# A change to a kernel

A Trainium2 kernel in raw Bass. Each change is traced through the code before it is run; then its result is given, and at the end why.

## The inputs

From the reference program:

~~~python
kernel_name = 'mk_seq_preln_d1_jaxref_r8_c4ad2c'
~~~

The reference program's inputs, by name, type and shape:

~~~text
L0_attn_x: float32 [8, 512, 128]
L0_attn_Wq: float32 [128, 16, 64]
L0_attn_bq: float32 [16, 64]
L0_attn_Wk: float32 [128, 16, 64]
L0_attn_bk: float32 [16, 64]
L0_attn_Wv: float32 [128, 16, 64]
L0_attn_bv: float32 [16, 64]
L0_attn_Wo: float32 [16, 64, 128]
L0_attn_bo: float32 [128]
L0_attn_gamma: float32 [128]
L0_attn_beta: float32 [128]
L0_ffn_router_w: float32 [64, 128]
L0_ffn_e_bias: float32 [64]
L0_ffn_Wg: float32 [64, 128, 64]
L0_ffn_Wu: float32 [64, 128, 64]
L0_ffn_Wd: float32 [64, 64, 128]
L0_ffn_SWg: float32 [128, 128]
L0_ffn_SWu: float32 [128, 128]
L0_ffn_SWd: float32 [128, 128]
~~~

## The kernel

This version passes the check below. Parts that the changes do not touch are left out, as marked.

~~~python
from contextlib import ExitStack
import concourse.bass as bass
from concourse import mybir
P = 128
F32 = mybir.dt.float32
F16 = mybir.dt.float16
BF16 = mybir.dt.bfloat16
ALU = mybir.AluOpType
ACT = mybir.ActivationFunctionType
AX = mybir.AxisListType
B, S, D = 8, 512, 128
H, K = 16, 64
HP = H // 2
PAIRS = B * HP
QT = S // P
TOK = B * S
NT = TOK // P
E, G, TOPG, TOPK = 64, 8, 4, 8
EG = E // G
EP = E // 2
TILES = EP + 1
ROUTE_SCALE = 2.5
LN_EPS, POST_EPS = 1e-5, 1e-3
ROW_SCALE = 1024.0
EXP_SHIFT = 5.0
Q1, Q2, K1, K2 = range(4)
ZQH, ZQL, ZKH, ZKL = range(4)
UNROLL = HP
FIRST, LAST = 4, 60
def layer(nc, x, Wq, bq, Wk, bk, Wv, bv, Wo, bo, gamma, beta, router_w, e_bias,
          Wg, Wu, Wd, SWg, SWu, SWd, out):
    with ExitStack() as ctx:
        def sem(name):
            return ctx.enter_context(nc.semaphore(name))
        ARENA = 53120
        arena = ctx.enter_context(nc.sbuf_tensor("arena", [P, ARENA], F32))
        top = [0]
        def take(words, at=None):
            if at is None:
                at = top[0]
                top[0] += words
                assert top[0] <= ARENA, top[0]
            return arena[:, at:at + words]
        def f16(ap):
            return ap.bitcast(F16)
        xn = take(NT * D).rearrange("p (t d) -> p t d", t=NT)
# ... lines 47 to 49 left out
        ident = take(P)
# ... lines 51 to 56 left out
        w_hi, w_lo = (f16(take(TILES * 3 * P // 2)).rearrange("p (t k n) -> p t k n", t=TILES, k=3) for _ in range(2))
# ... lines 58 to 87 left out
        def tiles4(ap):
            return ap.rearrange("p (t d) -> p t d", t=QT)
        dead = (B - 1) * S // 2
        top[0] = xT_hi_at
        xin, x2 = [tiles4(take(S))], [tiles4(take(S))]
        ya = tiles4(take(S))
        bn, mean_var = tiles4(take(QT * 6)), tiles4(take(QT * 2))
        veps, rstd, total, share = (take(QT) for _ in range(4))
        tri = take(G * G)
        assert top[0] <= xT_hi_at + dead
        top[0] = xT_lo_at
        xf = tiles4(take(S))
        fT_hi, fT_lo = ([f16(take(S // 2))] for _ in range(2))
        coefT = [take(S)[0:E, :]]
        scores = tiles4(take(QT * E))
        assert top[0] <= xT_lo_at + dead
        top[0] = wqkv_at
        work1, work2, work3, work4 = (take(QT * E) for _ in range(4))
        sfc = tiles4(take(QT * E))
        assert top[0] <= wqkv_at + 4 * (H * K // 2)
        top[0] = stack_at
        xin.append(tiles4(take(S)))
        x2.append(tiles4(take(S)))
        for ring in (fT_hi, fT_lo):
            ring.append(f16(take(S // 2)))
        coefT.append(take(S)[0:E, :])
        coef_b = take(4 * S).rearrange("p (r q) -> p r q", r=4)
        silu_g = take(3 * S).rearrange("p (r q) -> p r q", r=3)
        prod = take(2 * S).rearrange("p (r q) -> p r q", r=2)
        hid = take(6 * S).rearrange("p (r q) -> p r q", r=6)
        hid_hi, hid_lo = (f16(take(6 * S // 2)).rearrange("p (r q) -> p r q", r=6) for _ in range(2))
        ysb = take(S)
        bank = [ctx.enter_context(nc.psum_tensor(f"bank{i}", [P, 1024], F32)) for i in range(4)]
        ps_st = [bank[0], bank[1]]
        ps8 = [bank[i // 2][:, (i % 2) * 512:(i % 2) * 512 + 512] for i in range(8)]
        ps_max = ps8[4]
        ps_ctx = ps8[5]
        ps_proj = ps8[6]
        ps_turn = ps8[7]
        in_x0 = sem("in_x0")
        in_x = sem("in_x")
        in_qk = sem("in_qk")
        in_rest = sem("in_rest")
        w_in = [sem("w_in0"), sem("w_in1")]
        w_hi_done = sem("w_hi_done")
        w_split = sem("w_split")
        dve_step = sem("dve_step")
        act_step = sem("act_step")
        bv_spread = sem("bv_spread")
# ... lines 137 to 158 left out
        scores_t = sem("scores_t")
# ... lines 160 to 175 left out
        tr_c_hi = sem("tr_c_hi")
        tr_c_lo = sem("tr_c_lo")
        logits = sem("logits")
        sigm = sem("sigm")
        coef = sem("coef")
        sfc_done = sem("sfc_done")
        coef_t = sem("coef_t")
        coef_sb = sem("coef_sb")
        route_step = sem("route_step")
        coef_in = [sem(f"coef_in{i}") for i in range(4)]
        tri_done = sem("tri_done")
        g_ps = sem("g_ps")
        u_ps = sem("u_ps")
        silu_done = sem("silu_done")
        prod_done = sem("prod_done")
        hid_done = sem("hid_done")
        hid_hi_done = sem("hid_hi_done")
        hid_lo_done = sem("hid_lo_done")
        down_done = sem("down_done")
        y_copied = sem("y_copied")
        y_back = sem("y_back")
        out_ready = sem("out_ready")
        out_sent = sem("out_sent")
        def bank_c(m):
            return ps_max if isinstance(m, int) and m == 0 else ps_turn
        def block_0_at(p, s):
            if not isinstance(p, int) or p < LAST:
                return range(0)
            slot = (p - LAST) * 4 + s
            return range(slot + 1, slot + 2) if slot < 16 else range(slot * 3 - 31, min(slot * 3 - 28, C_PARTS))
        def wait(eng, s, value):
            if isinstance(value, int) and value <= 0:
                return
            eng.wait_ge(s, value)
        def upto(value, most):
            return min(value, most) if isinstance(value, int) else value
        def valid(pair, off=0):
            return not isinstance(pair, int) or 0 <= pair + off < PAIRS
        def steps(run, eng):
            for p in range(-3, FIRST):
                run(p, p % UNROLL, p // HP)
            with eng.Fori(0, (LAST - FIRST) // UNROLL) as i:
                for u in range(UNROLL):
                    run(i * UNROLL + (FIRST + u), (FIRST + u) % UNROLL, i + (FIRST + u) // HP)
            for p in range(LAST, PAIRS + 3):
                run(p, p % UNROLL, p // HP)
        def batch_of(u, batch, off):
            return (u + off) % HP, batch + (u + off) // HP
        def blocks(eng, run):
            run(0, 0, False)
            with eng.Fori(0, B // 2 - 1) as i:
                run(i * 2 + 1, 1, False)
                run(i * 2 + 2, 0, False)
            run(B - 1, 1, True)
        block = ctx.enter_context(nc.Block())
        @block.sync
        def _(sp):
            xv = x.rearrange("b (t p) d -> p (b t) d", p=P)
            def vector(dst, src, done):
                with nc.allow_non_contiguous_dma(reason="small vectors"):
                    sp.dma_start(dst, src.rearrange("h k -> (h k)").rearrange("(n p) -> p n", p=P)).then_inc(done, 16)
# ... lines 237 to 251 left out
            def run(p, u, batch):
                t = p + 3
                if valid(t):
                    wait(sp, scores_t, 4 * p)
                    if u % 4 == 0 and (not isinstance(p, int) or p == 0):
                        half, b = (1, batch) if u == 0 else (0, batch + 1)
                        if isinstance(p, int):
                            sp.wait_ge(tr_a_lo, 1)
                        else:
                            sp.wait_ge(v_proj, p)
                        for dst, src in zip(xT_of[half], (xT_hi, xT_lo)):
                            src = src[:, b * S:(b + 1) * S] if isinstance(b, int) else src[:, bass.ds(b * S, S)]
                            sp.dma_start(dst, src).then_inc(x_of[half], 16)
                    r, z, odd = (u + 3) % 4, (u + 3) % 2, (u + 3) % 2
                    sp.wait_ge(qk_lo, 2 * t + 2)
                    for h in range(2):
                        a = flat[h * K:(h + 1) * K, z, :, :]
                        high, low = stack[0:K, r, h, :, :], stack[K:P, r, h, :, :]
                        sp.dma_start(high[:, Q1:Q2 + 1, :], a[:, ZQH:ZQH + 1, :].broadcast_to([K, 2, S])).then_inc(stacked[odd], 16)
                        sp.dma_start(high[:, K1:K2 + 1, :], a[:, ZKH:ZKL + 1, :]).then_inc(stacked[odd], 16)
                        sp.dma_start(low[:, Q1:K1 + 1:2, :], a[:, ZQL:ZKH + 1, :]).then_inc(stacked[odd], 16)
                w = p + 2
                if u % 2 == 0 and (not isinstance(w, int) or 0 <= w < PAIRS):
                    v, vb = batch_of(u, batch, 2)
                    tile, r = vb * (HP // 2) + v // 2 + 1, (v // 2 + 1) % 2
                    wait(sp, w_split, tile - 1)
                    j = tile - 1
                    e2 = slice(2 * j, 2 * j + 2) if isinstance(j, int) else bass.ds(j * 2, 2)
                    for n, src in enumerate((Wg, Wu)):
                        sp.dma_start(w_raw[:, r, n, :].rearrange("p (e i) -> p e i", e=2),
                                     src[e2].rearrange("e h i -> h e i")).then_inc(w_in[r], 16)
                    sp.dma_start(w_raw[:, r, 2, :], Wd[e2].rearrange("e i h -> (e i) h")).then_inc(w_in[r], 16)
            steps(run, sp)
            xv = x.rearrange("b (t p) d -> b p t d", p=P)
            ov = out.rearrange("b (t p) d -> b p t d", p=P)
            def rows(n):
                return slice(n, n + 1) if isinstance(n, int) else bass.ds(n, 1)
            def load_x(m, r):
                sp.dma_start(xin[r], xv[rows(m)].rearrange("o p t d -> p (o t) d")).then_inc(x_in[r], 16)
            def send(n, r):
                sp.wait_ge(out_ready, n + 1)
                sp.dma_start(ov[rows(n)].rearrange("o p t d -> p (o t) d"), x2[r]).then_inc(out_sent, 16)
            def run_block(n, r, last):
                for k in range(1, TILES):
                    if k == 1:
                        sp.wait_ge(coef_sb, n + 1)
                    if k > 4 or not isinstance(n, int) or n > 0:
                        sp.wait_ge(hid_done, n * TILES + (k - 4 + 1 if k > 4 else k - 5 + 1))
                    sp.dma_start(coef_b[:, (k - 1) % 4, :],
                                 coefT[r][2 * k - 2:2 * k, :].unsqueeze(1).broadcast_to([2, E, S])).then_inc(coef_in[(k - 1) % 4], 16)
                    if k == 1 and not last:
                        load_x(n + 1, 1 - r)
                    if k == 7 and (not isinstance(n, int) or n > 0):
                        send(n - 1, 1 - r)
            sp.wait_ge(scores_t, 4 * LAST)
            load_x(0, 0)
            blocks(sp, run_block)
            send(B - 1, (B - 1) % 2)
            sp.wait_ge(out_sent, 16 * B)
        @block.gpsimd
        def _(pool):
            pool.memset(ident, 0.0).then_inc(pool_const, 1)
            pool.wait_ge(pool_const, 1)
            pool.affine_select(out=ident, in_=ident, compare_op=ALU.not_equal, fill=1.0, base=0,
# ... lines 316 to 321 left out
            def deviations(tiles, counted):
                pool.wait_ge(dve_step, counted)
                pool.tensor_tensor(stat[:, 1, tiles], stat[:, 6, tiles], half_pow_a[:, tiles], ALU.pow).then_inc(a_rstd, 1)
            deviations(slice(0, QT), A_VAR0)
            pool.wait_ge(in_rest, 8 * 16)
            for n in range(HP):
                pool.tensor_copy(bv_rows[:, n, :], bv_c[:, n:n + 1].broadcast_to([P, P])).then_inc(bv_spread, 1)
            deviations(slice(QT, NT), A_VAR1)
            pool.wait_ge(a_rstd, 2)
# ... lines 331 to 334 left out
                last.then_inc(a_norm_pool, 1)
            def route(m, r, k):
                if k == 1 and isinstance(m, int) and m == 0:
                    pool.wait_ge(scores_t, 4 * LAST)
                    pool.memset(tri, 1.0).then_inc(tri_done, 1)
                    pool.wait_ge(tri_done, 1)
                    pool.affine_select(out=tri.rearrange("p (g h) -> p g h", g=G), in_=tri.rearrange("p (g h) -> p g h", g=G),
                                       compare_op=ALU.is_gt, fill=0.0, base=0, pattern=[[1, G], [-1, G]],
                                       channel_multiplier=0).then_inc(tri_done, 1)
                if k in (3, 8):
                    pool.wait_ge(c_var, m * 2 + (1 if k == 3 else 2))
                    pool.tensor_tensor(rstd, veps, half_pow, ALU.pow).then_inc(rstd_done, 1)
                if k == 14:
                    pool.wait_ge(sigm, m + 1)
                    pool.tensor_tensor(sfc, scores, ebias_b.unsqueeze(1).broadcast_to([P, QT, E]),
                                       ALU.add).then_inc(sfc_done, 1)
                if k == 2:
                    count = m // 2 + 1 if isinstance(m, int) else block_i[0] + 2
                    pool.wait_ge(x_in[r], count * 16)
                    pool.tensor_tensor(xin[r], xin[r],
                                       beta_b.unsqueeze(1).broadcast_to([P, QT, D]), ALU.add).then_inc(xbeta, 1)
            def run(p, u, batch):
                def lo(s):
                    pool.wait_ge(exp_done, 4 * p + s + 1)
                    if s == 0:
                        wait(pool, ctx_ps, 4 * (p - 2) + 4)
                    pool.tensor_tensor(num_lo[:, u % 2, s, :, :], num[:, u % 2, s, :, :],
                                       num_hi[:, u % 2, s, :, :, 1], ALU.subtract).then_inc(lo_pool, 1)
                if valid(p):
                    for s in range(4):
                        lo(s)
                for s in range(4):
                    for k in block_0_at(p, s):
                        route(0, 0, k)
            steps(run, pool)
            def tile(t, r):
                pool.wait_ge(hid_hi_done, t + 1)
                wait(pool, down_done, t - 5)
                pool.tensor_tensor(hid_lo[:, r, :], hid[:, r, :], hid_hi[:, r, :],
                                   ALU.subtract).then_inc(hid_lo_done, 1)
            block_i = [None]
            def run_block(n, r, last):
                for k in range(1, TILES if last else TILES + 1):
                    tile(n * TILES + k, (r * TILES + k) % 6)
                    if not last:
                        route(n + 1, 1 - r, k)
            tile(0, 0)
            run_block(0, 0, False)
            with pool.Fori(0, B // 2 - 1) as i:
                block_i[0] = i
                run_block(i * 2 + 1, 1, False)
                run_block(i * 2 + 2, 0, False)
            run_block(B - 1, 1, True)
        @block.scalar
        def _(act):
            n_act = [0]
            def step(ins):
                ins.then_inc(act_step, 1)
                n_act[0] += 1
# ... lines 394 to 403 left out
            def hi_block(n):
                act.wait_ge(tr_a, n + 1)
                nc.scalar.activation(xT_hi[:, n * S:(n + 1) * S], ps8[n % 4], ACT.Copy).then_inc(tr_a_hi, 1)
            def rest_of_a(p, s):
                if (p, s) == (-2, 2):
                    act.wait_ge(in_rest, 8 * 16)
                    step(nc.scalar.activation(wv_hi, raw_v.rearrange("p (n c) -> p n c", n=HP), ACT.Copy))
                    step(nc.scalar.activation(wo_hi, raw_o.rearrange("p (n c) -> p n c", n=HP), ACT.Copy))
                    act.wait_ge(router_t, 1)
                    step(nc.scalar.activation(router_hi, ps8[5][:, 0:E], ACT.Copy))
                    assert n_act[0] == ACT_REST
                if (p, s) in TURN_AT:
                    for n in TURN_AT[p, s]:
                        hi_block(n)
            hi_block(0)
            def route(m, r, k):
                if k == 11:
                    act.wait_ge(tr_c, m + 1)
                    nc.scalar.activation(fT_hi[r], bank_c(m), ACT.Copy).then_inc(tr_c_hi, 1)
                if k == 14:
                    act.wait_ge(logits, m + 1)
                    nc.scalar.activation(scores, bank_c(m)[:, 0:QT * E].rearrange("p (t e) -> p t e", t=QT), ACT.Sigmoid).then_inc(sigm, 1)
                if k == 30:
                    act.wait_ge(coef_t, m + 1)
                    nc.scalar.activation(coefT[r], bank_c(m)[0:E, :], ACT.Copy).then_inc(coef_sb, 1)
            def run(p, u, batch):
                t = p + 3
                def hi(which, n):
                    act.wait_ge(qk_proj, 2 * t + which + 1)
                    if which == 0 and (not isinstance(t, int) or t >= 2):
                        act.wait_ge(max_scores, 8 * (t - 2) + 1)
                    bias = (bq8, bk_c)[which]
                    nc.scalar.activation(flat[:, (u + 3) % 2, (ZQH, ZKH)[which], :], ps_proj, ACT.Identity,
                                         bias=bias[:, n:n + 1]).then_inc(qk_hi, 1)
                for s in range(4):
                    if valid(p):
                        act.wait_ge(scores_t, 4 * p + s + 1)
                        if s == 0:
                            wait(act, ctx_ps, 4 * (p - 2) + 4)
                        if isinstance(p, int) and p == 0 and s == 0:
                            act.wait_ge(dve_step, A_DONE)
                        nc.scalar.activation(num[:, u % 2, s, :, :],
                                             ps_st[s % 2][:, :].rearrange("p (h q) -> p h q", h=2),
                                             ACT.Exp).then_inc(exp_done, 1)
                    if s == 2 and valid(p, 1):
                        act.wait_ge(maxrow_ps, p + 1 + 1)
                        nc.scalar.activation(stack[K:K + 2, (u + 1) % 4, :, Q2, :],
                                             ps_turn[K:K + 2, :].unsqueeze(1).broadcast_to([2, 2, S]),
                                             ACT.Copy).then_inc(maxrow, 1)
                    if valid(p, -1):
                        h, q0 = s // 2, 2 * (s % 2)
                        act.wait_ge(rden_done, 4 * (p - 1) + s + 1)
                        if s == 0:
                            wait(act, ctx_t, p - 3 + 1)
                        for q in range(2):
                            last = nc.scalar.activation(ctxn[:, (u + 1) % 2, q0 + q, h * K:(h + 1) * K],
                                                        ps_ctx[:, q * P:q * P + K], ACT.Copy,
                                                        scale=rden[:, s % 2, q:q + 1])
                        last.then_inc(ctx_done, 1)
                    if s == 0 and valid(t):
                        hi(0, batch_of(u, batch, 3)[0])
                    if s == 1 and valid(t):
                        hi(1, batch_of(u, batch, 3)[0])
                    if s == 2 and valid(p):
                        act.wait_ge(v_proj, p + 1)
                        wait(act, ctx_ps, 4 * (p - 2) + 4)
                        nc.scalar.activation(v_hi[:, u % 2, :, :, 0:K],
                                             ps_proj.rearrange("p (t h c) -> p t h c", t=QT, h=2),
                                             ACT.Copy).then_inc(v_hi_done, 1)
                    if s == 0 and valid(p, -2):
                        act.wait_ge(ctx_t, p - 2 + 1)
                        wait(act, y_ps, p - 4 + 1)
                        nc.scalar.activation(ctxT_hi[:, u % 2, :], ps_turn, ACT.Copy).then_inc(ctx_hi, 1)
                    if isinstance(p, int) and p < 0:
                        rest_of_a(p, s)
                    for k in block_0_at(p, s):
                        route(0, 0, k)
            steps(run, act)
            def silu(t, r):
                act.wait_ge(g_ps, t + 1)
                wait(act, prod_done, t - 2)
                nc.scalar.activation(silu_g[:, r % 3, :], ps8[r % 3], ACT.Silu).then_inc(silu_done, 1)
            def hid_hi_tile(t, r):
                act.wait_ge(hid_done, t + 1)
                wait(act, down_done, t - 5)
                nc.scalar.activation(hid_hi[:, r, :], hid[:, r, :], ACT.Copy).then_inc(hid_hi_done, 1)
            def take_sum(n):
                act.wait_ge(down_done, (n + 1) * TILES)
                nc.scalar.activation(ysb, ps8[6], ACT.Copy).then_inc(y_copied, 1)
            def run_block(n, r, last):
                for k in range(1, TILES if last else TILES + 1):
                    silu(n * TILES + k, (r * TILES + k) % 6)
                    hid_hi_tile(n * TILES + (k - 1), (r * TILES + k - 1) % 6)
                    if k == 2 and (not isinstance(n, int) or n > 0):
                        take_sum(n - 1)
                    if not last:
                        route(n + 1, 1 - r, k)
                if last:
                    hid_hi_tile(n * TILES + (TILES - 1), (r * TILES + TILES - 1) % 6)
            silu(0, 0)
            blocks(act, run_block)
            take_sum(B - 1)
        @block.vector
        def _(dve):
            n_step = [0]
            def step(ins):
                ins.then_inc(dve_step, 1)
                n_step[0] += 1
                dve.wait_ge(dve_step, n_step[0])
            def step_no_wait(ins):
                ins.then_inc(dve_step, 1)
                n_step[0] += 1
            stats_a = take(NT * 6, numlo_at).rearrange("p (t k) -> p t k", k=6)
            def statistics(t0, t1):
                for t in range(t0, t1):
                    step_no_wait(nc.vector.bn_stats(stats_a[:, t, :], xn[:, t, :]))
            def variance(t0, t1, expected):
                dve.wait_ge(dve_step, n_step[0])
                m0, m1, c0, c1 = (stats_a[:, t0:t1, i] for i in (1, 4, 2, 5))
                st = stat[:, :, t0:t1]
                step_no_wait(nc.vector.tensor_tensor(st[:, 2, :], m0, m1, ALU.add))
                step_no_wait(nc.vector.tensor_tensor(st[:, 3, :], m0, m1, ALU.subtract))
                step(nc.vector.tensor_tensor(st[:, 4, :], c0, c1, ALU.add))
                step_no_wait(nc.vector.tensor_scalar(st[:, 0, :], st[:, 2, :], 0.5, None, ALU.mult))
# ... lines 528 to 543 left out
            def weights_lo(dst, hi_, raw, scale=1.0):
                step_no_wait(nc.vector.scalar_tensor_tensor(
                    out=dst, in0=raw.rearrange("p (n c) -> p n c", n=HP), scalar=scale, in1=hi_,
                    op0=ALU.mult, op1=ALU.subtract))
# ... lines 548 to 551 left out
            def lo_block(n):
                dve.wait_ge(tr_a_hi, n + 1)
                nc.vector.tensor_tensor(xT_lo[:, n * S:(n + 1) * S], ps8[n % 4], xT_hi[:, n * S:(n + 1) * S],
                                        ALU.subtract).then_inc(tr_a_lo, 1)
# ... lines 556 to 580 left out
            def route(m, r, k):
                counted = [ROUTE_AT.get(k, 0)]
                def own(ins):
                    ins.then_inc(route_step, 1)
                    counted[0] += 1
                def settled():
                    dve.wait_ge(route_step, m * ROUTE_STEPS + counted[0])
                def then(ins):
                    own(ins)
                    settled()
                def all_tiles(row):
                    return row.unsqueeze(1).broadcast_to([P, QT, row.shape[1]])
# ... lines 593 to 663 left out
                if k == 21:
                    settled()
                    if isinstance(m, int) and m == 0:
                        dve.wait_ge(tri_done, 2)
                    then(nc.vector.tensor_tensor(taken, taken, all_tiles(tri), ALU.mult))
                    own(nc.vector.tensor_tensor(work3, work3, work4, ALU.max))
# ... lines 670 to 685 left out
                    settled()
                if k == 26:
                    then(nc.vector.tensor_scalar(work3, work3, -2.0e38, None, ALU.is_lt))
                    own(nc.vector.tensor_tensor(sfc, scores, taken, ALU.mult))
                if k == 27:
                    settled()
                    then(nc.vector.tensor_reduce(total, sfc, AX.X, ALU.add))
                    then(nc.vector.tensor_scalar(total, total, 1e-20, 1 / ROUTE_SCALE, ALU.add, ALU.mult))
                    own(nc.vector.reciprocal(share, total))
                if k == 28:
                    settled()
                    nc.vector.tensor_tensor(sfc, sfc, share.unsqueeze(2).broadcast_to([P, QT, E]), ALU.mult).then_inc(coef, 1)
                assert counted[0] == ROUTE_AT.get(k, 0) + ROUTE_COUNT.get(k, 0), k
            def run(p, u, batch):
                t = p + 3
                def row_max(s, h):
                    pair, q, up = p + 1 + (s + 2) // 4, (s + 2) % 4, u + 1 + (s + 2) // 4
                    if not valid(pair):
                        return
                    dve.wait_ge(max_scores, 8 * pair + 2 * q + h + 1)
                    if q == 0 and h == 0:
                        wait(dve, negmax_done, pair - 1)
                    nc.vector.tensor_reduce(rmax[:, up % 2, q, h:h + 1], ps_max, AX.X, ALU.max).then_inc(max_done, 1)
                    if q == 3 and h == 1:
                        dve.wait_ge(max_done, 8 * pair + 8)
                        wait(dve, maxrow_ps, pair - 1)
                        nc.vector.tensor_scalar(negmax[:, up % 2, :, :], rmax[:, up % 2, :, :], -1.0 / ROW_SCALE,
                                                EXP_SHIFT / ROW_SCALE, ALU.mult, ALU.add).then_inc(negmax_done, 1)
                for s in range(4):
                    if s == 0 and valid(p, -3):
                        _, b = batch_of(u, batch, -3)
                        dve.wait_ge(y_ps, p - 3 + 1)
                        wait(dve, y_added, p - 3)
                        dst = xn[:, bass.ds(b * QT, QT), :] if not isinstance(b, int) else xn[:, b * QT:b * QT + QT, :]
                        nc.vector.tensor_tensor(dst, ps_turn.rearrange("p (t d) -> p t d", t=QT), dst,
                                                ALU.add).then_inc(y_added, 1)
                    row_max(s, 0)
                    if valid(p, -1):
                        dve.wait_ge(ctx_ps, 4 * (p - 1) + s + 1)
                        wait(dve, ctx_done, 4 * (p - 1) + s - 1)
                        nc.vector.reciprocal(rden[:, s % 2, :], ps_ctx[:, K:K + P + 1:P]).then_inc(rden_done, 1)
                    if s == 3 and (not isinstance(p, int) or -2 <= p - u % 2 < PAIRS):
# ... lines 728 to 731 left out
                        if u % 2 == 0:
                            dve.wait_ge(w_in[v // 2 % 2], (half + 1) * 48)
                            nc.vector.tensor_scalar(w_hi[:, dst, :, :], raw, 1.0, None, ALU.mult).then_inc(w_hi_done, 1)
                        else:
                            dve.wait_ge(w_hi_done, tile + 1)
                            nc.vector.tensor_tensor(w_lo[:, dst, :, :], raw, w_hi[:, dst, :, :],
                                                    ALU.subtract).then_inc(w_split, 1)
                    if s == 1 and valid(p, -2):
                        dve.wait_ge(ctx_hi, p - 2 + 1)
                        nc.vector.tensor_tensor(ctxT_lo[:, u % 2, :], ps_turn, ctxT_hi[:, u % 2, :],
                                                ALU.subtract).then_inc(ctx_lo, 1)
                    row_max(s, 1)
                    if s < 2 and valid(t):
                        n = batch_of(u, batch, 3)[0]
                        dve.wait_ge(qk_hi, 2 * t + s + 1)
                        nc.vector.scalar_tensor_tensor(out=flat[:, (u + 3) % 2, (ZQL, ZKL)[s], :], in0=ps_proj,
                                                       scalar=(bq8, bk_c)[s][:, n:n + 1],
                                                       in1=flat[:, (u + 3) % 2, (ZQH, ZKH)[s], :],
                                                       op0=ALU.add, op1=ALU.subtract).then_inc(qk_lo, 1)
                    if s == 2 and valid(p):
                        dve.wait_ge(v_hi_done, p + 1)
                        nc.vector.tensor_tensor(v_lo[:, u % 2, :, :, :],
                                                ps_proj.rearrange("p (t h c) -> p t h c", t=QT, h=2),
                                                v_hi[:, u % 2, :, :, 0:K], ALU.subtract).then_inc(v_lo_done, 1)
                    if isinstance(p, int) and p < 0:
                        rest_of_a(p, s)
                    for k in block_0_at(p, s):
                        route(0, 0, k)
            steps(run, dve)
            def tile(n, r, k):
                if k >= TILES:
                    n, r, k = n + 1, 1 - r, k - TILES
                t, i = n * TILES + k, r * TILES + k
                if k > 0:
                    dve.wait_ge(coef_in[(k - 1) % 4], n * (EP // 4 * 16) + ((k - 1) // 4 + 1) * 16)
                dve.wait_ge(silu_done, t + 1)
                dve.wait_ge(u_ps, t + 1)
                if k > 0:
                    nc.vector.tensor_tensor(prod[:, i % 2, :], silu_g[:, i % 3, :], ps8[3 + i % 3],
                                            ALU.mult).then_inc(prod_done, 1)
                    dve.wait_ge(prod_done, t + 1)
                wait(dve, hid_lo_done, t - 5)
                if k > 0:
                    nc.vector.tensor_tensor(hid[:, i % 6, :], prod[:, i % 2, :], coef_b[:, (k - 1) % 4, :],
                                            ALU.mult).then_inc(hid_done, 1)
                else:
                    nc.vector.tensor_tensor(hid[:, i % 6, :], silu_g[:, i % 3, :], ps8[3 + i % 3],
                                            ALU.mult).then_inc(hid_done, 1)
                    dve.wait_ge(hid_done, t + 1)
                    nc.vector.tensor_copy(prod[:, i % 2, 0:2], hid[:, i % 6, 0:2]).then_inc(prod_done, 1)
            def add_sum(n, r):
                dve.wait_ge(y_back, n + 1)
                nc.vector.tensor_tensor(x2[r], ps8[7].rearrange("p (t d) -> p t d", t=QT), x2[r],
                                        ALU.add).then_inc(out_ready, 1)
            def run_block(n, r, last):
                for k in range(1, TILES if last else TILES + 1):
                    tile(n, r, k)
                    if k == 3 and (not isinstance(n, int) or n > 0):
                        add_sum(n - 1, 1 - r)
                    if not last:
                        route(n + 1, 1 - r, k)
            dve.wait_ge(y_added, PAIRS)
            tile(0, 0, 0)
            blocks(dve, run_block)
            add_sum(B - 1, (B - 1) % 2)
        @block.tensor
        def _(pe):
            def mm(out_, lhsT, rhs, start, stop):
                return nc.tensor.matmul(out_, lhsT, rhs, start=start, stop=stop, skip_group_check=True)
            def product(out_, a_hi, a_lo, b_hi, b_lo, start=True, stop=True):
                mm(out_, a_hi, b_hi, start, False)
                mm(out_, a_hi, b_lo, False, False)
                return mm(out_, a_lo, b_hi, False, stop)
            def transposes(n):
                if n >= NORM_POOL:
                    pe.wait_ge(a_norm_pool, n - NORM_POOL + 1)
                elif n >= 1:
                    pe.wait_ge(a_norm, n)
                if n >= 4:
                    pe.wait_ge(tr_a_lo, n - 3)
                for t in range(QT):
                    last = nc.tensor.transpose(ps8[n % 4][:, t * P:(t + 1) * P], xn[:, n * QT + t, :], ident)
                last.then_inc(tr_a, 1)
            def rest_of_a(p, s):
                if (p, s) == (-2, 1):
                    pe.wait_ge(in_rest, 8 * 16)
                    nc.tensor.transpose(ps8[5][:, 0:E], router_raw[0:E, :], ident[0:E, 0:E]).then_inc(router_t, 1)
                if (p, s) == (-2, 3):
                    pe.wait_ge(bv_spread, HP)
# ... lines 821 to 833 left out
            def tokens(pair, u, off=0, n=S):
                if isinstance(pair, int):
                    at = pair // HP * S + off
                    return xT_hi[:, at:at + n], xT_lo[:, at:at + n]
                return tuple(x_[:, off:off + n] for x_ in xT_of[u % HP // (HP // 2)])
            def route(m, r, k):
                if k == 8:
                    pe.wait_ge(xf_done, m + 1)
                    if isinstance(m, int) and m == 0:
                        pe.wait_ge(max_done, 8 * PAIRS)
                    for t in range(QT):
                        last = nc.tensor.transpose(bank_c(m)[:, t * P:(t + 1) * P], xf[:, t, :], ident)
                    last.then_inc(tr_c, 1)
                if k == 11:
                    pe.wait_ge(tr_c_lo, m + 1)
                    for t in range(QT):
                        ts_ = slice(t * P, (t + 1) * P)
                        last = product(bank_c(m)[:, t * E:(t + 1) * E], fT_hi[r][:, ts_], fT_lo[r][:, ts_], router_hi, router_lo)
                    last.then_inc(logits, 1)
                if k == 27:
                    if isinstance(m, int) and m == 0:
                        pe.wait_ge(coef, 1)
                    for t in range(QT):
                        last = nc.tensor.transpose(bank_c(m)[0:E, t * P:(t + 1) * P], sfc[:, t, :], ident)
                    last.then_inc(coef_t, 1)
            def gate_up(n, r, k):
                if k >= TILES:
                    n, r, k = n + 1, 1 - r, k - TILES
                t, i = n * TILES + k, r * TILES + k
                wait(pe, silu_done, t - 2)
                product(ps8[i % 3], w_hi[:, k, 0, :], w_lo[:, k, 0, :], fT_hi[r], fT_lo[r]).then_inc(g_ps, 1)
                wait(pe, prod_done, t - 2)
                product(ps8[3 + i % 3], w_hi[:, k, 1, :], w_lo[:, k, 1, :], fT_hi[r], fT_lo[r]).then_inc(u_ps, 1)
            def run(p, u, batch):
                t = p + 3
                def query_tile(s, h):
                    pair, q, up = p + 1 + (s + 2) // 4, (s + 2) % 4, u + 1 + (s + 2) // 4
                    if not valid(pair):
                        return
                    if q == 0 and h == 0:
                        half = (p + 2) // 2 if isinstance(p, int) else batch * (HP // 2) + (u + 2) // 2
                        pe.wait_ge(stacked[up % 2], 96 * (half + 1))
                    wait(pe, max_done, 8 * pair + 2 * q + h)
                    st = stack[:, up % 4, h, :, :]
                    mm(ps_max, st[:, Q1, q * P:(q + 1) * P], st[:, K1, :], True, True).then_inc(max_scores, 1)
                for s in range(4):
                    if valid(p):
                        if s == 0:
                            pe.wait_ge(maxrow, p + 1)
                        if isinstance(p, int) and p == 0 and s == 0:
                            pe.wait_ge(tr_a_lo, B)
                        wait(pe, exp_done, 4 * p + s - 1)
                        ks = slice(s * P, (s + 1) * P)
                        for h in range(2):
# ... lines 888 to 890 left out
                            last = mm(o, st[0:K + 2, K2, ks], st[0:K + 2, Q2, :], False, True)
                        last.then_inc(scores_t, 1)
                    if valid(p, -1):
                        h, q0, o = s // 2, 2 * (s % 2), (u + 1) % 2
                        wait(pe, ctx_done, 4 * (p - 1) + s)
                        if s == 0:
                            pe.wait_ge(v_lo_done, p)
# ... lines 898 to 911 left out
                    if s == 2 and valid(p, 1):
                        wait(pe, ctx_lo, p - 2 + 1)
                        if isinstance(p, int):
                            wait(pe, maxrow, p + 1)
# ... lines 916 to 919 left out
                    if s < 2 and valid(t):
# ... lines 921 to 928 left out
                        else:
                            pe.wait_ge(qk_lo, 2 * t + 1)
                        product(ps_proj, wh[:, n, :], wl[:, n, :], *tokens(t, u + 3)).then_inc(qk_proj, 1)
                    if s == 2 and valid(p):
                        n, _ = batch_of(u, batch, 0)
                        pe.wait_ge(qk_lo, upto(2 * t + 2, 2 * PAIRS))
                        for k in range(QT):
                            last = product(ps_proj[:, k * P:(k + 1) * P], *tokens(p, u, k * P, P),
                                           wv_hi[:, n, :], wv_lo[:, n, :])
                        last.then_inc(v_proj, 1)
                    if s == 3 and valid(p, -2):
                        n, _ = batch_of(u, batch, -2)
                        pe.wait_ge(ctx_lo, p - 2 + 1)
                        pe.wait_ge(maxrow, upto(p + 1 + 1, PAIRS))
                        for k in range(QT):
                            ks = slice(k * P, (k + 1) * P)
# ... lines 945 to 948 left out
                    if s == 0 and valid(p, -2):
                        wait(pe, y_added, p - 2)
                        if isinstance(p, int):
                            wait(pe, maxrow, upto(p + 1, PAIRS))
                        pe.wait_ge(ctx_done, 4 * (p - 2) + 4)
                        for k in range(QT):
# ... lines 955 to 962 left out
                    if isinstance(p, int) and (p, s) == (PAIRS + 1, 1):
                        pe.wait_ge(w_split, TILES)
                        pe.wait_ge(exp_done, 4 * PAIRS)
                        gate_up(0, 0, 0)
            steps(run, pe)
            def down(n, r, k):
                if k == TILES:
                    n, r, k = n + 1, 1 - r, 0
                t, i = n * TILES + k, r * TILES + k
                pe.wait_ge(hid_lo_done, t + 1)
                if k == 0:
                    wait(pe, y_copied, n)
                product(ps8[6], w_hi[:, k, 2, :], w_lo[:, k, 2, :], hid_hi[:, i % 6, :], hid_lo[:, i % 6, :],
                        start=k == 0, stop=k == TILES - 1).then_inc(down_done, 1)
            def transpose_sum(n):
                pe.wait_ge(y_copied, n + 1)
                for k in range(QT):
                    last = nc.tensor.transpose(ps8[7][:, k * P:(k + 1) * P], ysb[:, k * P:(k + 1) * P], ident)
                last.then_inc(y_back, 1)
            def run_block(n, r, last):
                for k in range(1, TILES if last else TILES + 1):
                    if not (last and k + 4 >= TILES):
                        gate_up(n, r, k + 4)
                    if k == 27 and not last:
                        pe.wait_ge(coef, n + 2)
                    down(n, r, k)
                    if not last:
                        route(n + 1, 1 - r, k)
                transpose_sum(n)
            pe.wait_ge(coef_sb, 1)
            for k in range(1, 5):
                gate_up(0, 0, k)
            down(0, 0, 0)
            blocks(pe, run_block)
A_VAR0 = QT + 7
XN_READY = A_VAR0 + QT
QK_READY = XN_READY + 3
A_VAR1 = QK_READY + NT - QT + 7
A_DONE = A_VAR1 + 4
ACT_QK = 1 + 8 + 2
ACT_REST = ACT_QK + 3
STATS_AT = {(-3, 0): (QT, 3 * QT), (-3, 1): (3 * QT, 5 * QT), (-3, 2): (5 * QT, 6 * QT),
            (-2, 0): (6 * QT, 7 * QT), (-2, 1): (7 * QT, NT)}
NORM_AT = {(-2, 3): (1, 2), (-1, 0): (3, 4), (-1, 1): (5,)}
NORM_POOL = 6
TURN_AT = {(-1, 0): (1,), (-1, 1): (2, 3), (-1, 2): (4, 5), (-1, 3): (6, 7)}
ROUTE_COUNT = {1: 1, 2: QT, 3: QT, 4: QT, 6: QT, 7: QT, 8: QT, 16: 2, 17: 4, 18: 3, 19: 2,
               20: 2, 21: 2, 22: 2, 23: 1, 24: QT, 25: QT, 26: 2, 27: 3, 28: 0}
ROUTE_AT = {k: sum(c for j, c in ROUTE_COUNT.items() if j < k) for k in ROUTE_COUNT}
C_PARTS = 31
ROUTE_STEPS = sum(ROUTE_COUNT.values())
_INS = ["x", "Wq", "bq", "Wk", "bk", "Wv", "bv", "Wo", "bo", "gamma", "beta"]
_FFN = ["router_w", "e_bias", "Wg", "Wu", "Wd", "SWg", "SWu", "SWd"]
def kernel(**inputs):
    import numpy as np
    import concourse.bacc as bacc
    from concourse.bass_utils import run_bass_kernel_spmd
    nc = bacc.Bacc("TRN2", target_bir_lowering=False, num_devices=1)
    arrays, args = {}, []
    for name in ["L0_attn_" + n for n in _INS] + ["L0_ffn_" + n for n in _FFN]:
        a = np.ascontiguousarray(inputs[name])
        arrays[f"in_{name}"] = a
        args.append(nc.dram_tensor(f"in_{name}", a.shape, mybir.dt.from_np(a.dtype), kind="ExternalInput").ap())
    out = nc.dram_tensor("out_0", (B, S, D), F32, kind="ExternalOutput").ap()
# ... lines 1027 to 1030 left out
~~~

## The check

Each version is built for the chip and then run in the instruction-level simulator with its race detector on. The run must end, and the outputs must be finite and agree with the reference within bounds. A version can fail by a data race, a semaphore race, a deadlock, NaN or inf, wrong values, a read of memory that it has not written, or a refusal by the build. The simulator fills memory that was never written with NaN and refuses most reads of bytes that still belong to an earlier tile.

## Change 1, to the kernel above

~~~diff
--- before.py
+++ after.py
@@ -18,6 +18,7 @@
 E, G, TOPG, TOPK = 64, 8, 4, 8
 EG = E // G
 EP = E // 2
+EXPERT = 64
 TILES = EP + 1
 ROUTE_SCALE = 2.5
 LN_EPS, POST_EPS = 1e-5, 1e-3
@@ -94,11 +95,12 @@
         bn, mean_var = tiles4(take(QT * 6)), tiles4(take(QT * 2))
         veps, rstd, total, share = (take(QT) for _ in range(4))
         tri = take(G * G)
+        twice = take(E)
         assert top[0] <= xT_hi_at + dead
         top[0] = xT_lo_at
         xf = tiles4(take(S))
         fT_hi, fT_lo = ([f16(take(S // 2))] for _ in range(2))
-        coefT = [take(S)[0:E, :]]
+        coef_split = [f16(take(S // 2))]
         scores = tiles4(take(QT * E))
         assert top[0] <= xT_lo_at + dead
         top[0] = wqkv_at
@@ -110,8 +112,8 @@
         x2.append(tiles4(take(S)))
         for ring in (fT_hi, fT_lo):
             ring.append(f16(take(S // 2)))
-        coefT.append(take(S)[0:E, :])
-        coef_b = take(4 * S).rearrange("p (r q) -> p r q", r=4)
+        coef_split.append(f16(take(S // 2)))
+        spread = f16(take(E * EXPERT // 2)).rearrange("p (t n) -> p t n", t=EP)
         silu_g = take(3 * S).rearrange("p (r q) -> p r q", r=3)
         prod = take(2 * S).rearrange("p (r q) -> p r q", r=2)
         hid = take(6 * S).rearrange("p (r q) -> p r q", r=6)
@@ -124,6 +126,10 @@
         ps_ctx = ps8[5]
         ps_proj = ps8[6]
         ps_turn = ps8[7]
+        ps_gate = [ps8[0], ps8[1]]
+        ps_up = [ps8[2], ps8[3]]
+        ps_coef = [ps8[4], ps8[5]]
+        ps_down = ps8[6]
         in_x0 = sem("in_x0")
         in_x = sem("in_x")
         in_qk = sem("in_qk")
@@ -182,7 +188,9 @@
         coef_t = sem("coef_t")
         coef_sb = sem("coef_sb")
         route_step = sem("route_step")
-        coef_in = [sem(f"coef_in{i}") for i in range(4)]
+        coef_lo = sem("coef_lo")
+        spread_done = sem("spread_done")
+        coef_ps = sem("coef_ps")
         tri_done = sem("tri_done")
         g_ps = sem("g_ps")
         u_ps = sem("u_ps")
@@ -292,17 +300,11 @@
                 sp.wait_ge(out_ready, n + 1)
                 sp.dma_start(ov[rows(n)].rearrange("o p t d -> p (o t) d"), x2[r]).then_inc(out_sent, 16)
             def run_block(n, r, last):
-                for k in range(1, TILES):
-                    if k == 1:
-                        sp.wait_ge(coef_sb, n + 1)
-                    if k > 4 or not isinstance(n, int) or n > 0:
-                        sp.wait_ge(hid_done, n * TILES + (k - 4 + 1 if k > 4 else k - 5 + 1))
-                    sp.dma_start(coef_b[:, (k - 1) % 4, :],
-                                 coefT[r][2 * k - 2:2 * k, :].unsqueeze(1).broadcast_to([2, E, S])).then_inc(coef_in[(k - 1) % 4], 16)
-                    if k == 1 and not last:
-                        load_x(n + 1, 1 - r)
-                    if k == 7 and (not isinstance(n, int) or n > 0):
-                        send(n - 1, 1 - r)
+                sp.wait_ge(coef_sb, n + 1)
+                if not last:
+                    load_x(n + 1, 1 - r)
+                if not isinstance(n, int) or n > 0:
+                    send(n - 1, 1 - r)
             sp.wait_ge(scores_t, 4 * LAST)
             load_x(0, 0)
             blocks(sp, run_block)
@@ -341,6 +343,7 @@
                     pool.affine_select(out=tri.rearrange("p (g h) -> p g h", g=G), in_=tri.rearrange("p (g h) -> p g h", g=G),
                                        compare_op=ALU.is_gt, fill=0.0, base=0, pattern=[[1, G], [-1, G]],
                                        channel_multiplier=0).then_inc(tri_done, 1)
+                    pool.tensor_tensor(twice, ident[:, 0:E], ident[:, E:P], ALU.add).then_inc(tri_done, 1)
                 if k in (3, 8):
                     pool.wait_ge(c_var, m * 2 + (1 if k == 3 else 2))
                     pool.tensor_tensor(rstd, veps, half_pow, ALU.pow).then_inc(rstd_done, 1)
@@ -373,11 +376,17 @@
                 pool.tensor_tensor(hid_lo[:, r, :], hid[:, r, :], hid_hi[:, r, :],
                                    ALU.subtract).then_inc(hid_lo_done, 1)
             block_i = [None]
+            def selectors():
+                pool.wait_ge(scores_t, 4 * PAIRS)
+                pool.wait_ge(tri_done, 3)
+                pool.tensor_copy(spread.rearrange("p t (e n) -> p (t e) n", e=2),
+                                 twice.unsqueeze(2).broadcast_to([P, E, EXPERT])).then_inc(spread_done, 1)
             def run_block(n, r, last):
                 for k in range(1, TILES if last else TILES + 1):
                     tile(n * TILES + k, (r * TILES + k) % 6)
                     if not last:
                         route(n + 1, 1 - r, k)
+            selectors()
             tile(0, 0)
             run_block(0, 0, False)
             with pool.Fori(0, B // 2 - 1) as i:
@@ -425,7 +434,7 @@
                     nc.scalar.activation(scores, bank_c(m)[:, 0:QT * E].rearrange("p (t e) -> p t e", t=QT), ACT.Sigmoid).then_inc(sigm, 1)
                 if k == 30:
                     act.wait_ge(coef_t, m + 1)
-                    nc.scalar.activation(coefT[r], bank_c(m)[0:E, :], ACT.Copy).then_inc(coef_sb, 1)
+                    nc.scalar.activation(coef_split[r][0:E, :], bank_c(m)[0:E, :], ACT.Copy).then_inc(coef_sb, 1)
             def run(p, u, batch):
                 t = p + 3
                 def hi(which, n):
@@ -482,19 +491,19 @@
             def silu(t, r):
                 act.wait_ge(g_ps, t + 1)
                 wait(act, prod_done, t - 2)
-                nc.scalar.activation(silu_g[:, r % 3, :], ps8[r % 3], ACT.Silu).then_inc(silu_done, 1)
+                nc.scalar.activation(silu_g[:, r % 3, :], ps_gate[r % 2], ACT.Silu).then_inc(silu_done, 1)
             def hid_hi_tile(t, r):
                 act.wait_ge(hid_done, t + 1)
                 wait(act, down_done, t - 5)
                 nc.scalar.activation(hid_hi[:, r, :], hid[:, r, :], ACT.Copy).then_inc(hid_hi_done, 1)
             def take_sum(n):
                 act.wait_ge(down_done, (n + 1) * TILES)
-                nc.scalar.activation(ysb, ps8[6], ACT.Copy).then_inc(y_copied, 1)
+                nc.scalar.activation(ysb, ps_down, ACT.Copy).then_inc(y_copied, 1)
             def run_block(n, r, last):
                 for k in range(1, TILES if last else TILES + 1):
                     silu(n * TILES + k, (r * TILES + k) % 6)
                     hid_hi_tile(n * TILES + (k - 1), (r * TILES + k - 1) % 6)
-                    if k == 2 and (not isinstance(n, int) or n > 0):
+                    if k == 3 and (not isinstance(n, int) or n > 0):
                         take_sum(n - 1)
                     if not last:
                         route(n + 1, 1 - r, k)
@@ -692,6 +701,10 @@
                     then(nc.vector.tensor_reduce(total, sfc, AX.X, ALU.add))
                     then(nc.vector.tensor_scalar(total, total, 1e-20, 1 / ROUTE_SCALE, ALU.add, ALU.mult))
                     own(nc.vector.reciprocal(share, total))
+                if k == 31:
+                    dve.wait_ge(coef_sb, m + 1)
+                    nc.vector.tensor_tensor(coef_split[r][E:P, :], bank_c(m)[0:E, :], coef_split[r][0:E, :],
+                                            ALU.subtract).then_inc(coef_lo, 1)
                 if k == 28:
                     settled()
                     nc.vector.tensor_tensor(sfc, sfc, share.unsqueeze(2).broadcast_to([P, QT, E]), ALU.mult).then_inc(coef, 1)
@@ -762,20 +775,19 @@
                 if k >= TILES:
                     n, r, k = n + 1, 1 - r, k - TILES
                 t, i = n * TILES + k, r * TILES + k
-                if k > 0:
-                    dve.wait_ge(coef_in[(k - 1) % 4], n * (EP // 4 * 16) + ((k - 1) // 4 + 1) * 16)
                 dve.wait_ge(silu_done, t + 1)
                 dve.wait_ge(u_ps, t + 1)
                 if k > 0:
-                    nc.vector.tensor_tensor(prod[:, i % 2, :], silu_g[:, i % 3, :], ps8[3 + i % 3],
+                    nc.vector.tensor_tensor(prod[:, i % 2, :], silu_g[:, i % 3, :], ps_up[i % 2],
                                             ALU.mult).then_inc(prod_done, 1)
                     dve.wait_ge(prod_done, t + 1)
                 wait(dve, hid_lo_done, t - 5)
                 if k > 0:
-                    nc.vector.tensor_tensor(hid[:, i % 6, :], prod[:, i % 2, :], coef_b[:, (k - 1) % 4, :],
+                    dve.wait_ge(coef_ps, n * EP + k)
+                    nc.vector.tensor_tensor(hid[:, i % 6, :], prod[:, i % 2, :], ps_coef[(k - 1) % 2],
                                             ALU.mult).then_inc(hid_done, 1)
                 else:
-                    nc.vector.tensor_tensor(hid[:, i % 6, :], silu_g[:, i % 3, :], ps8[3 + i % 3],
+                    nc.vector.tensor_tensor(hid[:, i % 6, :], silu_g[:, i % 3, :], ps_up[i % 2],
                                             ALU.mult).then_inc(hid_done, 1)
                     dve.wait_ge(hid_done, t + 1)
                     nc.vector.tensor_copy(prod[:, i % 2, 0:2], hid[:, i % 6, 0:2]).then_inc(prod_done, 1)
@@ -860,10 +872,15 @@
                 if k >= TILES:
                     n, r, k = n + 1, 1 - r, k - TILES
                 t, i = n * TILES + k, r * TILES + k
-                wait(pe, silu_done, t - 2)
-                product(ps8[i % 3], w_hi[:, k, 0, :], w_lo[:, k, 0, :], fT_hi[r], fT_lo[r]).then_inc(g_ps, 1)
-                wait(pe, prod_done, t - 2)
-                product(ps8[3 + i % 3], w_hi[:, k, 1, :], w_lo[:, k, 1, :], fT_hi[r], fT_lo[r]).then_inc(u_ps, 1)
+                wait(pe, silu_done, t - 1)
+                product(ps_gate[i % 2], w_hi[:, k, 0, :], w_lo[:, k, 0, :], fT_hi[r], fT_lo[r]).then_inc(g_ps, 1)
+                wait(pe, prod_done, t - 1)
+                product(ps_up[i % 2], w_hi[:, k, 1, :], w_lo[:, k, 1, :], fT_hi[r], fT_lo[r]).then_inc(u_ps, 1)
+                if k > 0:
+                    if k == 1:
+                        pe.wait_ge(coef_lo, n + 1)
+                    wait(pe, hid_done, t - 1)
+                    mm(ps_coef[(k - 1) % 2], spread[:, k - 1, :], coef_split[r], True, True).then_inc(coef_ps, 1)
             def run(p, u, batch):
                 t = p + 3
                 def query_tile(s, h):
@@ -972,7 +989,7 @@
                 pe.wait_ge(hid_lo_done, t + 1)
                 if k == 0:
                     wait(pe, y_copied, n)
-                product(ps8[6], w_hi[:, k, 2, :], w_lo[:, k, 2, :], hid_hi[:, i % 6, :], hid_lo[:, i % 6, :],
+                product(ps_down, w_hi[:, k, 2, :], w_lo[:, k, 2, :], hid_hi[:, i % 6, :], hid_lo[:, i % 6, :],
                         start=k == 0, stop=k == TILES - 1).then_inc(down_done, 1)
             def transpose_sum(n):
                 pe.wait_ge(y_copied, n + 1)
@@ -989,7 +1006,7 @@
                     if not last:
                         route(n + 1, 1 - r, k)
                 transpose_sum(n)
-            pe.wait_ge(coef_sb, 1)
+            pe.wait_ge(spread_done, 1)
             for k in range(1, 5):
                 gate_up(0, 0, k)
             down(0, 0, 0)
@@ -1009,7 +1026,7 @@
 ROUTE_COUNT = {1: 1, 2: QT, 3: QT, 4: QT, 6: QT, 7: QT, 8: QT, 16: 2, 17: 4, 18: 3, 19: 2,
                20: 2, 21: 2, 22: 2, 23: 1, 24: QT, 25: QT, 26: 2, 27: 3, 28: 0}
 ROUTE_AT = {k: sum(c for j, c in ROUTE_COUNT.items() if j < k) for k in ROUTE_COUNT}
-C_PARTS = 31
+C_PARTS = 32
 ROUTE_STEPS = sum(ROUTE_COUNT.values())
 _INS = ["x", "Wq", "bq", "Wk", "bk", "Wv", "bv", "Wo", "bo", "gamma", "beta"]
 _FFN = ["router_w", "e_bias", "Wg", "Wu", "Wd", "SWg", "SWu", "SWd"]
~~~

### Trace

1. The diff in order.
   - `EXPERT = 64`.
   - `twice` (64 words) joins the `xT_hi` dead region. `coefT[0]` (512 words) becomes f16 `coef_split[0]` (256), so `scores` moves down. `coefT[1]` becomes `coef_split[1]`, and `coef_b` (2048) becomes f16 `spread` (2048).
   - PSUM: gate on `ps8[0..1]`, up on `ps8[2..3]`, coefficients on `ps8[4..5]`, down on `ps8[6]`.
   - Semaphores: `coef_in` goes; `coef_lo`, `spread_done`, `coef_ps` arrive.
   - Sync: the coefficient DMAs and their `hid_done` waits go; `load_x` and `send` remain.
   - Pool: builds `twice` (third `tri_done`), then `spread`.
   - Scalar: writes `coef_split[r][0:E]`, reads `ps_gate[r % 2]`, and `take_sum` moves from k=2 to k=3.
   - Vector: `route` k=31 writes the low half; `tile` reads `ps_up` and `ps_coef`.
   - Tensor: tighter `gate_up` waits and a new matmul; `coef_sb` wait replaced by `spread_done`.
   - `C_PARTS = 32`.

2. Space. `xT_hi` region: 3*512 + 24 + 8 + 16 + 64 + 64 = 1712 words against `dead` = 7*256 = 1792. `xT_lo` region: 512 + 256 + 256 + 256 + 256 = 1536. In the stack list everything after `coef_split[1]` sits 256 words lower, and the total falls. Both asserts hold.

3. Dead bytes under the new names. `twice` is written after `pool.wait_ge(scores_t, 4 * LAST)`. Its words 1648 to 1712 belong to batch 6 of `xT_hi`, while pairs 56 and up are batch 7. `spread` sits in the stack, words 1792 to 3840. Pool waits `scores_t, 4 * PAIRS`, met by the last score matmul; the Trainium skill (TensorE) says matmuls complete in program order, so the row-maximum matmuls are finished too. The maxrow writes and stack DMAs feed matmuls through `maxrow` and `stacked`. `silu_g`, now at 3840, is written after `g_ps`, which comes later on the tensor queue than those scores. `prod` and `hid` follow `y_added, PAIRS`. The shifted buffers are safe.

4. Does the third `tri_done` increment spoil `dve.wait_ge(tri_done, 2)`? The increments come from memset, affine_select and the add, on one queue. The Trainium skill (GPSIMD) says a core starts instruction N+1 only after its share of N, and an instruction completes when all cores have, so value 2 cannot precede affine_select. `twice` reads `ident`, and `selectors` waits for 3 before reading it: core-to-core staleness cannot arise.

5. Contents and shapes. `spread` is 4096 halves, viewed [128, 32, 128]. Row q, column block e holds `twice[q, e]`, which is 1 for q = e or q = e + 64. The (t e) merge has strides 128 and 64, contiguous. Selector k-1 sends hi+lo of expert 2k-2 to outputs 0..63 and 2k-1 to 64..127, matching the weight layout `p (e i)`. The products are by one or zero, so the split sum keeps about fp16-pair accuracy. Both operands are f16 over 128 partitions; the output is 512 fp32, one bank.

6. Is the new Vector write legal? `coef_split[r][E:P, :]` takes PSUM 0:64 and SBUF 0:64 and writes partitions 64:128. There is one PSUM input and one SBUF input, as the PSUM rule demands. The Vector page of the skill tracks input and output start quadrants separately (R and W), which presumes they may differ. The refusal and the hang that this page describes concern SBUF inputs that start apart, and here there is only one SBUF input. Scalar fills 0:64 and `coef_sb` orders it before this read; both engines reading `bank_c` are ordered by that same wait. All 128 rows are written before `coef_lo`.

7. `C_PARTS` = 32: slot 20 (p=65, s=0) gives range(29, 32), so k=31 now runs; slot 21 is range(32, 32). At k=31 the count assert is 0 == 0. Vector waits for `coef_sb` 1, from Scalar k=30 in slot 20, which waits for `coef_t` from tensor k=27 in slot 20, which waits for `coef` from Vector k=28 in slot 19. In p=65 the Vector `y_added` 63 precedes its k=31, so the tensor and scalar context work before k=30 can advance. Part of the tensor `run` is left out; the visible chain closes.

8. Bank reuse. Tile t uses parity i%2, and TILES = 33 is odd with r alternating, so i and t agree in parity. Gate t waits `silu_done` t-1, meaning tile t-2 was read; up waits `prod_done` t-1. Coefficient bank (k-1)%2 waits `hid_done` t-1: for k=3 that covers tile 1; for k=1 of batch 1 (t=34, bank 0) it covers tiles 0..32, including k=31. Vector waits `coef_ps` n*32+k: 1 first, 32 at the end of batch 0, 33 next. `silu_g`, still ring 3, has `prod_done` t-2.

9. First tiles: `gate_up(0,0,0)` writes `ps8[0]` and `ps8[2]` after `exp_done, 4 * PAIRS`. k=1 writes `ps8[1]` and `ps8[3]`, also covered. The dropped `coef_sb` wait guarded `ps8[4]`, now guarded by `coef_lo` 1, which follows Vector's read of it. `ps8[5]` is first written at k=2 after `hid_done` 1, itself after `y_added, PAIRS`. No bank is taken early.

10. Does the shorter lookahead deadlock? At loop k the tensor queue needs tile k+2 multiplied before `down` k.
    - k=1 needs tile 3; `hid` 3 needs no `hid_lo` yet.
    - k=8: `gate_up` 12 needs tile 10, before route 8. Scalar's k=11 waits `tr_c` after `hid_hi` 10, so Vector has passed tile 10 by then.
    - k=11: `gate_up` 15 needs tile 13, and Scalar waits `logits` only at 14, after `silu(14)`.
    - k=27: `gate_up` 31 needs tile 29. Vector gives `coef` at 28 and goes on to 29.
    - Suspicious spot: k=30, next batch's k=1, waits `coef_lo` n+2 and `hid_done` through tile 32. Vector supplies `coef_lo` after tile 31 from Scalar's k=30, which needs `coef_t` issued at tensor k=27. Tiles 31 and 32 have their gate, up and coefficient matmuls from loops 27 and 28, and `hid` 32 needs `hid_lo_done` only through tile 26, well behind `down` 29.

    No cycle. Some Vector `route` waits are left out.

11. Batch boundary. Tensor k=32 issues next k=3, needing tiles through 1, then `down` 32; k=33 issues next k=4, needing tiles through 2, then `down` of next k=0 waits `y_copied`. Scalar does `silu(3)` (its `g_ps` came before `down` 32), `hid_hi` 2, then `take_sum`. Vector's `add_sum` follows tile 3 and waits `y_back`; tile 3 needs nothing after it. `transpose_sum` writes `ps8[7]` after the k=30 `coef_lo` wait, hence after Vector's k=31 read of it.

12. Removed waits on sync. `load_x(n+1)` keeps `coef_sb` n+1. The old xin half belonged to batch n-1, whose routing finished in block n-2. For n=0, xin[1] in the stack is written after `coef_sb` 1, which comes after tensor k=27 at p=65, past all scores. `send` waits `out_ready`, and `load_x` precedes it, so Pool's k=2 can run and `add_sum` is reachable. `coef_split[r]` is rewritten at k=30 of block m-1; Scalar's `silu(30)` there saw a `g_ps` issued after batch m-2's last coefficient matmul.

13. Forecast: nothing visible fails. The riskiest new access is the coefficient matmul into `ps8[4]` and its wait at the batch edge; `pe.wait_ge(coef_lo, n + 1)` orders it and step 10 shows it can be met. Residual doubt lies in hidden `route` waits and the partition-shifted Vector write. A pass is expected.

Verdict before the run: it passes the check (chance of passing: 83 in 100).

### Result

The version passed the check. It also gave the right result on a Trainium2 chip.

## Why change 1 passed

A near version failed with a data race:

~~~text
RaceCondition: Serialization hazard (Pool instruction with Q7 core 4 reading SBUF partitions 64-79 then Pool instruction with Q7 core 0 reading SBUF partitions 64-79): the earlier instruction is Pool instruction #291 and engine Pool is only synchronized with Pool instructions through #286 when the current instruction issues; two Q7 cores both reading, or both writing, the same 16 SBUF partitions at the same time can corrupt data and hang the Pool engine (seen on trn2 hardware). Make the Pool engine wait for the earlier instruction's completion before it issues the current one.
Earlier instruction:
[cut]
~~~

From that version to this one:

~~~diff
--- before.py
+++ after.py
@@ -96,4 +96,5 @@
         veps, rstd, total, share = (take(QT) for _ in range(4))
         tri = take(G * G)
+        twice = take(E)
         assert top[0] <= xT_hi_at + dead
         top[0] = xT_lo_at
@@ -343,4 +344,5 @@
                                        compare_op=ALU.is_gt, fill=0.0, base=0, pattern=[[1, G], [-1, G]],
                                        channel_multiplier=0).then_inc(tri_done, 1)
+                    pool.tensor_tensor(twice, ident[:, 0:E], ident[:, E:P], ALU.add).then_inc(tri_done, 1)
                 if k in (3, 8):
                     pool.wait_ge(c_var, m * 2 + (1 if k == 3 else 2))
@@ -377,7 +379,7 @@
             def selectors():
                 pool.wait_ge(scores_t, 4 * PAIRS)
-                for e in range(0, P, E):
-                    pool.tensor_copy(spread[e:e + E].rearrange("p t (e n) -> p (t e) n", e=2),
-                                     ident[e:e + E, e:e + E].unsqueeze(2).broadcast_to([E, E, EXPERT])).then_inc(spread_done, 1)
+                pool.wait_ge(tri_done, 3)
+                pool.tensor_copy(spread.rearrange("p t (e n) -> p (t e) n", e=2),
+                                 twice.unsqueeze(2).broadcast_to([P, E, EXPERT])).then_inc(spread_done, 1)
             def run_block(n, r, last):
                 for k in range(1, TILES if last else TILES + 1):
@@ -1005,5 +1007,5 @@
                         route(n + 1, 1 - r, k)
                 transpose_sum(n)
-            pe.wait_ge(spread_done, 2)
+            pe.wait_ge(spread_done, 1)
             for k in range(1, 5):
                 gate_up(0, 0, k)
~~~

The easiest place to break was the Pool queue inside `selectors`. In the near version its loop ran two copies, the second over `spread[64:128]` and `ident[64:128, 64:128]`. The message names the hazard: two Q7 cores both reading, or both writing, the same 16 partitions, and it asks that Pool wait for the earlier instruction; its core numbers fit cores counted from the operand's start partition.

A copy starting at 64 gives partitions 64-79 to core 0. A full-height instruction starting at 0 gives them to core 4, as the message prints. The first half-copy covers only 0-63, so #291 cannot be it. It is likely the full-height `sfc` add of `route` k=14, the last Pool instruction printed before `selectors`; the message does not name it. `pool.wait_ge(scores_t, 4 * PAIRS)` waits on tensor work and left Pool synchronised only through #286.

This version adds the two halves of `ident` into `twice` and issues one copy of `twice.unsqueeze(2).broadcast_to([P, E, EXPERT])` into all of `spread`. Both start at partition 0 and span 128, so each core keeps its own partitions across neighbouring instructions. `pool.wait_ge(tri_done, 3)` orders the read of `twice` after its write.

The trace in hindsight. The forecast was right. No single step decided it: steps 8 to 11 close the banks and waits by count, and step 5 shows that the selector sums the two halves. The trace missed the core map: step 4 asks only about completion order and stale reads between cores, never whether operands start at one partition, which the near version shows to be the live risk. Steps 7 and 10 lean on left-out lines of `run` and `route` and say so. The result settles those doubts and the partition-shifted write of `coef_split[r][E:P, :]` in step 6, on the chip too.

To carry over. When a change adds a Pool compute instruction, compare its operands' start partitions with those of its Pool neighbours: a start at 64 beside a full-height start at 0 puts two Q7 cores on the same partitions unless Pool waits for the earlier completion.
